# Transformer block: expert feed-forward, causal attention, routed experts and gated recurrence

A Trainium2 kernel in raw Bass, and a series of changes to it. Each change is traced through the code, then its result is given.

The kernel takes four batches of 512 tokens through an expert feed-forward, attention, a second feed-forward, a routed expert stage, a gated recurrence and another routed stage. Lists and one dict built in Python (`side`, `KEYS`, `nmisc`, `slots`, `plan_pe`) fix the step at which each engine issues each piece. Attention has 16 groups of four heads; each group has 11 P1 units, whose row maxima VectorE takes, and 11 P2 units, which ScalarE exponentiates, and all units rotate through the six PSUM banks `SL`. Before the recurrence, small projections and transposes share the bank `MB`, and the matmul of entry k of `nmisc` waits for k increments of `misc_free`. SP copies key rows from `krow` into three `kz` buffers and counts the copies on `kz_in`; semaphores order the engines against each other.

## The inputs

The reference program's inputs, by name, type and shape:

~~~text
L0_attn_in_features: float32 [4, 512, 128]
L0_attn_q_proj_weight: float32 [128, 128]
L0_attn_k_proj_weight: float32 [128, 128]
L0_attn_v_proj_weight: float32 [128, 128]
L0_attn_o_proj_weight: float32 [128, 128]
L0_ffn_gate_w: float32 [16, 128]
L0_ffn_gate_bias: float32 [16]
L0_ffn_Wg: float32 [16, 64, 128]
L0_ffn_Wu: float32 [16, 64, 128]
L0_ffn_Wd: float32 [16, 128, 64]
L0_ffn_Ws_g: float32 [128, 128]
L0_ffn_Ws_u: float32 [128, 128]
L0_ffn_Ws_d: float32 [128, 128]
L1_attn_Wa: float32 [128, 128]
L1_attn_Wx: float32 [128, 128]
L1_attn_ba: float32 [128]
L1_attn_bx: float32 [128]
L1_attn_Lam: float32 [128]
L1_ffn_wg: float32 [128, 8]
L1_ffn_w1: float32 [8, 128, 512]
L1_ffn_b1: float32 [8, 512]
L1_ffn_w2: float32 [8, 512, 128]
L1_ffn_b2: float32 [8, 128]
~~~

## The kernel

This version passes the check below. Parts that the changes do not touch are left out, as marked.

~~~python
from contextlib import ExitStack
import concourse.bass as bass
from concourse import mybir
F32 = mybir.dt.float32
F32R = mybir.dt.float32r
BF16 = mybir.dt.bfloat16
U32 = mybir.dt.uint32
ALU = mybir.AluOpType
ACT = mybir.ActivationFunctionType
X = mybir.AxisListType.X
XY = mybir.AxisListType.XY
P = 128
B, S = 4, 512
TB = S // P
NT = B * TB
E0, I0, G0, TOPG, TOPK = 16, 64, 4, 2, 4
NH, DH = 16, 8
HG = NH // 4
E1, H1 = 8, 512
CAP = B * S // E1
HC = H1 // P
R_TOK, R_GATE, R_MEAN, R_RSTD, ROW = P, P + 1, P + 2, P + 3, P + 4
EPS = 1e-5
BIG = 1e30
C_ID, C_TRI, C_MASK, C_ME, C_MG, C_NI8, C_E256, C_CQ, C_CK, C_KB, C_TOK = 0, 128, 256, 384, 896, 928, 936, 944, 945, 946, 947
C_N = 963
W_UNIT = (0, 1024, 2048)
W_GATE = 2304
W_N = 2320
Q_OFF, K_OFF, V_OFF, O_OFF, A_OFF, X_OFF, G_OFF, PJ_N = 0, 512, 1024, 1152, 1280, 1408, 1536, 1544
V_LAM, V_BA, V_BX, V_B1 = 0, 1, 2, 3
ST_F0, ST_AT, ST_F1, ST_M0, ST_RG, ST_M1 = range(6)
Q_UNITS = ([(0, 0, 4, P)] + [(1, h, 2, 2 * P) for h in (0, 2)] + [(2, h, 1, 3 * P) for h in range(4)] +
           [(3, h, 1, 4 * P) for h in range(4)])
K_UNITS = ([(0, h, 1, 4 * P) for h in range(4)] + [(1, h, 1, 3 * P) for h in range(4)] +
           [(2, h, 2, 2 * P) for h in (0, 2)] + [(3, 0, 4, P)])
UN = len(K_UNITS)
K_LAST = [max(n for n, u in enumerate(K_UNITS) if u[0] == k) for k in range(TB)]
def build(nc, x_in, wup, wdn, proj, w1, w2, vecs, bias0, b2, consts, out):
    ctx = ExitStack()
    with ctx:
        def sb(name, shape, dt=F32):
            return ctx.enter_context(nc.sbuf_tensor(name, shape, dt))
        def sem(name):
            return ctx.enter_context(nc.semaphore(name))
# ... lines 46 to 98 left out
        otok = [pair[:, 1024 + S * i:1024 + S * i + S].rearrange("p (t h c) -> p t h c", t=TB, h=NH) for i in range(2)]
        lg, ex, wt, we = (sb(n, [P, 2 * TB, E1]) for n in ("lg", "ex", "wt", "we"))
        t4 = sb("t4", [P, 7, 2 * TB])
        ohb = sb("ohb", [P, NT, E1], BF16)
        idx_s, idx_t = sb("idx_s", [P, NT], U32), sb("idx_t", [P, NT], U32)
        xd = sb("xd", [P, NT, ROW])
        xe = [sil[:, i, 0:CAP].rearrange("p (t d) -> p t d", d=P) for i in range(2)]
        dh, dl = ([x[i][:, 0:CAP] for i in range(2)] for x in (xh, xl))
        hT = [pair[:, 1024 * i:1024 * i + 1024].rearrange("p (c t) -> p c t", c=HC) for i in range(2)]
        eos = [act[:, i, 0:CAP].rearrange("p (t d) -> p t d", d=P) for i in range(2)]
        empty = sb("empty", [P, ROW])
        rr, ii = arena_f[:, 0:2048], arena_f[:, 2048:4096]
        xf = sb("xf", [P, B * S])
        aa = xn[:, :, :].rearrange("p t d -> p (t d)")
        c8, one = sb("c8", [P, 1]), sb("one", [P, 1])
        ps = ctx.enter_context(nc.psum_tensor("ps", [P, 8, 512], F32))
        GU = [ps[:, 2 * i:2 * i + 2, :] for i in range(2)]
        TRB = [ps[:, 4 + i, :] for i in range(2)]
        YB = ps[:, 6, :]
        MB = ps[:, 7, :]
        SL = [ps[:, i, :] for i in range(6)]
        disp = [nc.dram_tensor(f"disp{m}", (E1 * CAP, ROW), F32, kind="Internal").ap() for m in range(2)]
        x_mid = nc.dram_tensor("x_mid", (B * S, P), F32, kind="Internal").ap()
        tok_out = [x_mid, out]
        ident = cst[:, C_ID:C_ID + P]
        def bank(op):
            return MB if at[op] < first_rg or op[0] == "XT" else ps[:, 7 - (at[op] - first_rg) % 4, :]
        in_c, in_x, in_w, in_p, in_v = (sem(n) for n in ("in_c", "in_x", "in_w", "in_p", "in_v"))
        in_w1, in_w2, in_xr = sem("in_w1"), sem("in_w2"), sem("in_xr")
        zeroed = sem("zeroed")
        c_cast = sem("c_cast")
        presets = sem("presets")
        pool_own = sem("pool_own")
        w_hi, w_lo = sem("w_hi"), sem("w_lo")
        dve = sem("dve")
        ln_stat, ln_rstd, ln_xn = sem("ln_stat"), sem("ln_rstd"), sem("ln_xn")
        xt_hi, xt_lo = sem("xt_hi"), sem("xt_lo")
        misc, misc_free = sem("misc"), sem("misc_free")
        up_done, silu_done, mul_done, cw_done = sem("up_done"), sem("silu_done"), sem("mul_done"), sem("cw_done")
        tr_done, at_done, dn_done, y_read = sem("tr_done"), sem("at_done"), sem("dn_done"), sem("y_read")
        routed, sig_done = sem("routed"), sem("sig_done")
        p1_done, p2_done, pv_done = sem("p1_done"), sem("p2_done"), sem("pv_done")
        max_done, exp_done, tri_done, pv_read = sem("max_done"), sem("exp_done"), sem("tri_done"), sem("pv_read")
        kz_in = [sem(f"kz_in{i}") for i in range(3)]
        x_att = sem("x_att")
        o_hi, o_lo = sem("o_hi"), sem("o_lo")
        lg_sub, lg_exp = sem("lg_sub"), sem("lg_exp")
        oh_done, idx_done, scat = sem("oh_done"), sem("idx_done"), sem("scat")
        in_xd = [sem(f"in_xd{e}") for e in range(E1)]
        d_hi, up1, ha, hb, dn1, eo_done = (sem(n) for n in ("d_hi", "up1", "ha", "hb", "dn1", "eo_done"))
        eo_out = [sem(f"eo_out{i}") for i in range(2)]
        gat = [sem(f"gat{b}") for b in range(B)]
        eo_idx, xe_done, kept = sem("eo_idx"), sem("xe_done"), sem("kept")
        rg_mm, rg_sig, rg_a, rg_a2, rg_sq, rg_y = (sem(n) for n in ("rg_mm", "rg_sig", "rg_a", "rg_a2", "rg_sq", "rg_y"))
        lam_abs, lam_exp, lam_done = sem("lam_abs"), sem("lam_exp"), sem("lam_done")
        NG, NU, NF = B * HG, UN * B * HG, 3 * NT
        P_LAG, V_LAG = 14, 18
        STEPS = range(NU + V_LAG)
        side = {}
        def put(key, i, *op):
            side.setdefault((key, i), []).append(op)
        def front(key, i, st, b, steps):
            for n, name in steps:
                put(key, i + n, name, st, b)
        L0_FRONT = [(0, "S"), (2, "A"), (3, "T"), (5, "R"), (6, "r0"), (7, "r1"), (8, "r2"), (9, "r3"), (10, "r4")]
        L1_FRONT = [(0, "S"), (2, "A"), (3, "T"), (4, "R1"), (5, "m1"), (6, "C"), (7, "m2"), (7, "m3")]
        front("pre", 0, ST_F0, 0, L0_FRONT)
        for b in range(1, B):
            front("f0", 3 * TB * (b - 1), ST_F0, b, L0_FRONT)
        for i in range(-30, NU + V_LAG + 20):
            for name, every, shift, count in (("S", UN * HG, -30, B), ("A", UN * HG, -26, B), ("T", UN * HG, -23, B),
                                              ("V", UN * HG, -15, B), ("M", UN, P_LAG - 2, NG), ("Q", UN, -8, NG),
                                              ("K", UN, -6, NG), ("OT", UN, V_LAG + 12, NG),
                                              ("FT", UN * HG, V_LAG + 48, B), ("PO", UN * HG, V_LAG + 52, B)):
                n, rest = divmod(i - shift, every)
                if rest == 0 and 0 <= n < count:
                    if i < 0:
                        put("f0", NF + 2 + i // 2, name, ST_AT, n)
                    elif i < len(STEPS):
                        put("at", i, name, ST_AT, n)
                    else:
                        put("f1", (i - len(STEPS)) // 2, name, ST_AT, n)
        front("at", NU - 2, ST_F1, 0, L0_FRONT[:4] + [(6, "r0"), (7, "r1"), (8, "r2"), (9, "r3"), (10, "r4")])
        for b in range(1, B):
            front("f1", 3 * TB * (b - 1), ST_F1, b, L0_FRONT)
        for b in range(B - 1):
            front("f1", 3 * TB * b + 15, ST_M0, b, L1_FRONT)
        front("m0", 0, ST_M0, B - 1, L1_FRONT)
        RG_ORDER = ("S0 S1 A0 A1 S2 T0 T1 S3 G0 A2 A3 T2 G1 T3 G2 G3 I0 I1 I2 I3 E0 E1 E2 E3 H0 H1 Y0 H2 Y1 H3 "
                    "s0 s1 Y2 Y3 a0 a1 s2 t0 t1 s3 r0 a2 a3 m0 t2 c0 r2 n0 p0 m2 t3 c2 r3 n2 p2 m3 c3 n3 p3").split()
        NAMES = {"Y": "YT", "s": "S", "a": "A", "t": "T", "r": "R1", "m": "m1", "c": "C", "n": "m2", "p": "m3"}
        for i, (name, b) in enumerate(RG_ORDER):
            put("rg", i, NAMES.get(name, name), ST_M1 if name.islower() else ST_RG, int(b))
        def beside(key, i):
            return side.get((key, i), ())
        KEYS = [("pre", 11), ("f0", NF + 3), ("at", len(STEPS)), ("f1", NF + 3), ("m0", 8), ("rg", len(RG_ORDER)), ("m1", 0)]
        nmisc, plan_pe, slots, norms = [], [], [], []
        def use(*op):
            plan_pe.append(op)
            nmisc.append(op)
        for key, count in KEYS:
            for i in range(count):
                if key == "at" and i < NU:
                    slots.append(("P1", i))
                    plan_pe.append(("P1", 0, i))
                for op in beside(key, i):
                    if op[0] == "G":
                        plan_pe.append(op)
                    if op[0] == "S":
                        norms.append(op[1:])
                    if op[0] in ("T", "R", "R1", "C", "V", "Q", "K", "M", "OT", "FT", "PO", "YT"):
                        use(*op)
                if key in ("f0", "f1"):
                    if i < NF:
                        plan_pe.append(("up", int(key[1]), i))
                    if 2 <= i < NF + 2:
                        plan_pe.append(("tr", int(key[1]), i - 2))
                    if i >= 3:
                        plan_pe.append(("y", int(key[1]), i - 3))
                if key == "at":
                    if 0 <= i - P_LAG < NU:
                        slots.append(("P2", i - P_LAG))
                        plan_pe.append(("P2", 0, i - P_LAG))
                    g, n = divmod(i - V_LAG, UN)
                    if i >= V_LAG and n in K_LAST:
                        plan_pe.append(("PV", 0, TB * g + K_LAST.index(n)))
            if key in ("m0", "m1"):
                for e in range(-1, E1 + 1):
                    if e + 1 < E1:
                        use("XT", int(key[1]), e + 1)
                    if 0 <= e < E1:
                        plan_pe.append(("U1", int(key[1]), e))
                    if e >= 1:
                        plan_pe.append(("D1", int(key[1]), e - 1))
        at = {op: i for i, op in enumerate(nmisc)}
        first_rg = at["T", ST_RG, 0]
        ln = {op: i for i, op in enumerate(norms)}
        part = {op: 2 if op[0] == ST_M0 else op[1] % 2 for op in norms}
        C_CASTS = 5 + 2
        PRESETS = 1 + 1 + 2 + 2 + 1
        hi_at = {op: i for i, op in enumerate(op for op in nmisc if op[0] in "TQK")}
        block = ctx.enter_context(nc.Block())
        def tile(st, b, j):
            return xn[:, TB * b + j, :]
        def sum_unit(j):
            return TB * (j // UN) + K_UNITS[j % UN][0]
        def router_tiles(st, b):
            return slice(TB * b, TB * b + (2 * TB if (st, b) == (ST_M1, 0) else TB))
        def router_step(st, b):
            return b if st == ST_M0 else B + max(b - 1, 0)
        def norm_apply(engine, st, b):
            engine.wait_ge(ln_rstd, ln[st, b] + 1)
            for j in range(TB):
                x = xs[:, TB * b + j, :]
                ins = engine.tensor_scalar(tile(st, b, j), x[:, 0:P], x[:, R_MEAN:R_RSTD],
                                           x[:, R_RSTD:ROW], ALU.subtract, ALU.mult)
            ins.then_inc(ln_xn, 1)
        @block.sync
        def _(sp):
# ... lines 258 to 272 left out
            def key_rows(g):
                sp.wait_ge(misc_free, at["K", ST_AT, g] + 1)
                if g >= 3:
                    sp.wait_ge(p2_done, UN * (g - 2))
                for h in range(4):
                    r = slice(32 * h, 32 * h + 32)
                    sp.dma_start(kz[g % 3][r, h, :].bitcast(F32), krow[g % 2][r, :].bitcast(F32)).then_inc(kz_in[g % 3], 16)
            for g in range(NG):
                key_rows(g)
            sp.wait_ge(pv_done, TB * NG)
            sp.dma_start(stage, w1).then_inc(in_w1, 16)
            sp.dma_start(w2s, w2).then_inc(in_w2, 16)
            def by_token(dram, b):
                return dram[S * b:S * b + S, :].rearrange("(t p) d -> p t d", p=P)
            for m in range(2):
                for b in range(B):
                    if m == 0:
                        sp.wait_ge(y_read, NT + TB * (b + 1))
                    else:
                        sp.wait_ge(misc_free, at["YT", ST_RG, b] + 1)
                    sp.dma_start(by_token(tok_out[m], b), xs[:, TB * b:TB * b + TB, 0:P]).then_inc(kept, 16)
                for e in range(E1):
# ... lines 295 to 305 left out
        def _(pool):
# ... lines 307 to 310 left out
            def power(st, b):
                L = ln[st, b]
                pool.wait_ge(ln_stat, L + 1)
                pool.tensor_tensor(xs[:, TB * b:TB * b + TB, R_RSTD], veps[:, L % 2, :], mhalf[:, :],
                                   ALU.pow).then_inc(ln_rstd, 1)
            def square(b):
                sl = slice(S * b, S * b + S)
                pool.wait_ge(rg_a, b + 1)
                pool.tensor_tensor(rr[:, sl], aa[:, sl], aa[:, sl], ALU.mult).then_inc(rg_a2, 1)
# ... lines 320 to 329 left out
            def diagonal(j):
                _, _, nh, w = K_UNITS[j % UN]
                pool.wait_ge(exp_done, j + 1)
                d = pt[j % 8][:, 0:nh * w].rearrange("p (h q) -> p h q", h=nh)[:, :, 0:P]
                pool.affine_select(out=d, in_=d, compare_op=ALU.is_ge, fill=0.0, base=0,
                                   pattern=[[0, nh], [1, P]], channel_multiplier=-1).then_inc(tri_done, 1)
# ... lines 336 to 357 left out
            def besides(key, i):
                for name, st, b in beside(key, i):
# ... lines 360 to 365 left out
                    if name == "E":
                        square(b)
            for key, count in KEYS:
                for i in range(count):
                    besides(key, i)
                    if key in ("f0", "f1") and i < NF:
                        weigh(int(key[1]), i)
                    if key == "at" and 0 <= i - P_LAG < NU:
                        diagonal(i - P_LAG)
                if key == "pre":
                    pool.memset(arena_r[:, 0:6144].bitcast(F32), 0.0).then_inc(presets, 1)
# ... lines 377 to 386 left out
        def _(sc):
            def split_hi(dst, src, wait, value):
                sc.wait_ge(wait, value)
                sc.copy(dst, src).then_inc(w_hi, 1)
# ... lines 391 to 396 left out
            def hi(st, b):
                L = ln[st, b]
                sc.wait_ge(misc, at["T", st, b] + 1)
                rows_t = bank(("T", st, b))
                ins = sc.copy(xh[part[st, b]][:, :], rows_t)
                if st == ST_RG:
                    ins = sc.copy(xf[:, S * b:S * b + S], rows_t)
                ins.then_inc(xt_hi, 1)
            def scores(st, b):
                s = 0 if st == ST_F0 else 1
                sc.wait_ge(misc, at["R", st, b] + 1)
                if b or s:
                    sc.wait_ge(routed, B * s + b)
                sc.activation(sig[:, :], MB[:, 0:TB * E0], ACT.Sigmoid).then_inc(misc_free, 1)
            def silu(s, i):
                n = 3 * NT * s + i
                w = 512 if i % 3 < 2 else P
                sc.wait_ge(up_done, n + 1)
                if n >= 2:
                    sc.wait_ge(mul_done, n - 1)
                sc.activation(sil[:, n % 2, 0:w], GU[n % 2][:, 0, 0:w], ACT.Silu).then_inc(silu_done, 1)
            def evac(s, i):
                n = 3 * NT * s + i
                w = 512 if i % 3 < 2 else P
                sc.wait_ge(tr_done, n + 1)
                if n >= 2:
                    sc.wait_ge(dn_done, n - 1)
                sc.copy(actT[:, n % 2, 0:w], TRB[n % 2][:, 0:w]).then_inc(at_done, 1)
            def exp_unit(j):
                _, _, nh, w = K_UNITS[j % UN]
                k = slots.index(("P2", j))
                src = SL[k % 6].rearrange("p (h q) -> p h q", h=nh)[:, :, 0:w]
                sc.wait_ge(p2_done, j + 1)
                if j >= 8:
                    sc.wait_ge(pv_done, sum_unit(j - 8) + 1)
                sc.activation(pt[j % 8][:, 0:nh * w].rearrange("p (h q) -> p h q", h=nh), src, ACT.Exp,
                              scale=DH ** -0.5).then_inc(exp_done, 1)
            def besides(key, i):
                for name, st, n in beside(key, i):
# ... lines 436 to 440 left out
                    if name == "V":
# ... lines 442 to 444 left out
                        if n >= 2:
                            sc.wait_ge(pv_done, TB * HG * (n - 1))
                        sc.copy(va[n % 2][:, :, :, 0:DH],
                                MB.rearrange("p (t h c) -> p t h c", h=NH, c=DH)).then_inc(misc_free, 1)
                    if name == "Q":
                        sc.wait_ge(misc, at[op] + 1)
# ... lines 451 to 479 left out
            def sums(g):
                sc.wait_ge(pv_done, TB * g + TB)
                if g >= 2:
                    sc.wait_ge(misc, at["OT", ST_AT, g - 2] + 1)
                sc.copy(ots[g % 2], YB).then_inc(pv_read, 1)
            def moe(m):
                def relu(e):
                    n = E1 * m + e
                    sc.wait_ge(up1, n + 1)
                    if n >= 2:
                        sc.wait_ge(dn1, n - 1)
                    for c in range(2):
                        ins = sc.activation(hT[e % 2][:, c, :], GU[e % 2][:, 0, CAP * c:CAP * c + CAP], ACT.Relu,
                                            bias=vec[:, V_B1 + HC * e + c:V_B1 + HC * e + c + 1])
                    ins.then_inc(ha, 1)
                for e in range(-1, E1):
# ... lines 496 to 498 left out
                    if e >= 0:
                        relu(e)
            for key, count in KEYS:
                for i in range(count):
                    besides(key, i)
                    if key == "at" and i == 8:
# ... lines 505 to 516 left out
                    if key == "at":
                        if 0 <= i - P_LAG < NU:
                            exp_unit(i - P_LAG)
                        if i >= V_LAG and (i - V_LAG) % UN == UN - 1:
                            sums((i - V_LAG) // UN)
                if key in ("m0", "m1"):
                    moe(int(key[1]))
        @block.vector
        def _(v):
            steps = [0]
            def did(ins):
                steps[0] += 1
                ins.then_inc(dve, 1)
            def settle():
                v.wait_ge(dve, steps[0])
            def link(ins):
                did(ins)
                settle()
            v.memset(one[:, :], 1.0).then_inc(c_cast, 1)
            v.wait_ge(in_c, 16)
            v.tensor_copy(xs[:, :, R_TOK], cst[:, C_TOK:C_TOK + NT]).then_inc(c_cast, 1)
            def split_lo(dst, src, high, count):
                v.wait_ge(w_hi, count)
                v.tensor_tensor(dst, src, high.bitcast(F32), ALU.subtract).then_inc(w_lo, 1)
            def norm_stats(st, b):
                L = ln[st, b]
# ... lines 543 to 551 left out
            def half_in(st, b):
                L = ln[st, b]
                v.wait_ge(ln_xn, L + 1)
                sl = slice(TB * b, TB * b + TB)
                did(v.scalar_tensor_tensor(xs[:, sl, 0:P], xn[:, sl, :], 0.5, xs[:, sl, 0:P], ALU.mult, ALU.add))
            def lo(st, b):
                L = ln[st, b]
                v.wait_ge(xt_hi, hi_at["T", st, b] + 1)
                v.tensor_tensor(xl[part[st, b]][:, :], bank(("T", st, b)), xh[part[st, b]][:, :].bitcast(F32),
                                ALU.subtract).then_inc(misc_free, 1)
            def compare(cmp, vals, n, groups):
                other = vals.unsqueeze(2).broadcast_to([P, groups, n, n])
                own = vals.unsqueeze(3).broadcast_to([P, groups, n, n])
                did(v.tensor_tensor(cmp[:, :, :, 0, :], other, own, ALU.is_gt))
                did(v.tensor_tensor(cmp[:, :, :, 1, :], other, own, ALU.is_ge))
            def tally(cmp, n, mask, dst, groups):
                flat = cmp.rearrange("p t e a f -> p t (e a f)")
                link(v.tensor_tensor(flat, flat, mask.unsqueeze(1).broadcast_to([P, groups, 2 * n * n]), ALU.mult))
                did(v.tensor_reduce(dst, cmp.rearrange("p t e a f -> p (t e) (a f)"), X, ALU.add))
            def rank_of(cmp, vals, n, mask, dst, groups):
                compare(cmp, vals, n, groups)
                settle()
                tally(cmp, n, mask, dst, groups)
                settle()
# ... lines 576 to 582 left out
            def group_scores(st, b):
                v.wait_ge(misc_free, at["R", st, b] + 1)
                link(v.tensor_tensor(sf.rearrange("p (t e) -> p t e", e=E0), sig[:, :].rearrange("p (t e) -> p t e", e=E0),
                                     b0s[:, :].unsqueeze(1).broadcast_to([P, TB, E0]), ALU.add))
# ... lines 587 to 593 left out
            def group_mask():
                settle()
                rank_of(cmpg, gs.rearrange("p (t g) -> p t g", g=G0), G0, mgb[:, :], grk, TB)
                link(v.tensor_scalar(gmk, grk, float(TOPG), None, ALU.is_lt))
                did(v.tensor_scalar(t1, gmk, -1.0, BIG, ALU.add, ALU.mult))
                link(v.tensor_tensor(mq, q, gmk.unsqueeze(2).broadcast_to([P, ng, 4]), ALU.mult))
                did(v.tensor_tensor(mq, mq, t1.unsqueeze(2).broadcast_to([P, ng, 4]), ALU.add))
# ... lines 601 to 611 left out
            def mul(s, i):
                n = 3 * NT * s + i
                w = 512 if i % 3 < 2 else P
                v.wait_ge(silu_done, n + 1)
                if n >= 3:
                    v.wait_ge(tr_done, n - 2)
                v.tensor_tensor(act[:, n % 3, 0:w], sil[:, n % 2, 0:w], GU[n % 2][:, 1, 0:w], ALU.mult).then_inc(mul_done, 1)
            def add_y(s, t):
                v.wait_ge(dn_done, 3 * NT * s + 3 * t + 3)
                v.scalar_tensor_tensor(xs[:, t, 0:P], YB[:, 0:P], 0.5, xs[:, t, 0:P], ALU.mult, ALU.add).then_inc(y_read, 1)
            def max_unit(i):
                g, n = divmod(i, UN)
                q, h0, nh, w = Q_UNITS[n]
                src = SL[slots.index(("P1", i)) % 6].rearrange("p (h k) -> p h k", h=nh)[:, :, 0:w]
                v.wait_ge(p1_done, i + 1)
                if n == 0 and g >= 2:
                    v.wait_ge(misc, at["M", ST_AT, g - 2] + 1)
                dst = mpad[g % 2][:, q, :].rearrange("p (h c) -> p h c", h=4)[:, h0:h0 + nh, 24]
                v.tensor_reduce(dst, src, X, ALU.max, negate=True).then_inc(max_done, 1)
            def rows(name, g, dst, column):
                v.wait_ge(xt_hi, hi_at[name, ST_AT, g] + 1)
                v.scalar_tensor_tensor(dst, qkh[:, :].bitcast(F32), cst[:, column:column + 1], MB,
                                       ALU.mult, ALU.add).then_inc(misc_free, 1)
            def besides(key, i):
                for name, st, n in beside(key, i):
# ... lines 637 to 666 left out
                    if name == "M":
                        v.wait_ge(misc, at[op] + 1)
                        if n >= 2:
                            v.wait_ge(p2_done, UN * (n - 1))
                        v.tensor_tensor(qaug[n % 2][:, :], qraw[n % 2][:, :].bitcast(F32), MB,
                                        ALU.add).then_inc(misc_free, 1)
                    if name == "Q":
                        if n >= 2:
                            v.wait_ge(p1_done, UN * (n - 1))
                        rows("Q", n, qraw[n % 2][:, :], C_CQ)
                    if name == "K":
                        if n >= 2:
                            v.wait_ge(kz_in[(n - 2) % 3], 64 * ((n - 2) // 3 + 1))
                        rows("K", n, krow[n % 2][:, :], C_CK)
                    if name == "OT":
                        v.wait_ge(misc, at[op] + 1)
                        if n % HG == 0 and n >= 2 * HG:
                            v.wait_ge(misc, at["FT", ST_AT, n // HG - 2] + 1)
                        o = MB.rearrange("p (t h c) -> p t h c", t=TB, c=32)
                        link(v.reciprocal(orec[:, :, :], o[:, :, :, DH]))
                        hg = n % HG
                        v.tensor_tensor(otok[(n // HG) % 2][:, :, 4 * hg:4 * hg + 4, :], o[:, :, :, 0:DH],
                                        orec[:, :, :].unsqueeze(3).broadcast_to([P, TB, 4, DH]),
                                        ALU.mult).then_inc(misc_free, 1)
                    if name == "FT":
                        v.wait_ge(o_hi, n + 1)
                        v.tensor_tensor(ol_[:, :], MB, oh_[:, :].bitcast(F32), ALU.subtract).then_inc(misc_free, 1)
                    if name in ("PO", "YT"):
                        v.wait_ge(misc, at[op] + 1)
                        sl = slice(TB * n, TB * n + TB)
                        v.tensor_tensor(xs[:, sl, 0:P], xs[:, sl, 0:P], bank(op).rearrange("p (t d) -> p t d", d=P),
                                        ALU.add).then_inc(misc_free, 1)
                    if name == "I":
                        sl = slice(S * n, S * n + S)
# ... lines 701 to 709 left out
            def settle_xs(st, b):
                if st == ST_AT:
                    v.wait_ge(y_read, TB * (b + 1))
                if st == ST_F1:
                    v.wait_ge(misc_free, at["PO", ST_AT, b] + 1)
                if st == ST_M0:
                    v.wait_ge(y_read, NT + TB * (b + 1))
                if st == ST_RG:
                    v.wait_ge(gat[b], 16)
                if st == ST_M1:
                    v.wait_ge(misc_free, at["YT", ST_RG, b] + 1)
            t_mx, t_sm, t_wm, t_pos, t_base, t_slot, t_off = (t4[:, n, :] for n in range(7))
            def router(st, b):
                bl = router_tiles(st, b)
                w = bl.stop - bl.start
                return bl, w, [P, w, E1], lambda x: x[:, 0:w].unsqueeze(2).broadcast_to([P, w, E1])
            def first_choice(st, b):
# ... lines 727 to 731 left out
                v.wait_ge(lg_sub, router_step(st, b) + 1)
                v.engine_nop().then_inc(misc_free, 1)
                ni = cst[:, C_NI8:C_NI8 + E1].unsqueeze(1).broadcast_to(wide)
                link(v.scalar_tensor_tensor(wt[:, 0:w, :], lg[:, 0:w, :], 0.0, ni, ALU.is_ge, ALU.mult))
# ... lines 736 to 741 left out
            def gates(st, b):
                bl, w, wide, each = router(st, b)
                v.wait_ge(lg_exp, router_step(st, b) + 1)
                link(v.tensor_reduce(t_sm[:, 0:w], ex[:, 0:w, :], X, ALU.add))
                link(v.reciprocal(t_sm[:, 0:w], t_sm[:, 0:w]))
                did(v.tensor_scalar(xs[:, bl, R_GATE], t_sm[:, 0:w], 0.5, None, ALU.mult))
            def positions(st, b):
# ... lines 749 to 751 left out
                link(v.tensor_tensor(wt[:, 0:w, :], before, ohb[:, bl, :], ALU.mult))
                v.engine_nop().then_inc(misc_free, 1)
                link(v.tensor_reduce(t_pos[:, 0:w], wt[:, 0:w, :], X, ALU.add))
                did(v.tensor_tensor(t_slot[:, 0:w], t_pos[:, 0:w], t_base[:, 0:w], ALU.add))
                link(v.tensor_scalar(t_off[:, 0:w], t_pos[:, 0:w], float(CAP), 2.0 * E1 * CAP, ALU.is_ge, ALU.mult))
                v.tensor_tensor(idx_s[:, bl], t_off[:, 0:w], t_slot[:, 0:w], ALU.add).then_inc(idx_done, 1)
            def moe(m):
# ... lines 759 to 793 left out
                for e in range(-1, E1 + 2):
                    if e + 1 < E1:
                        v.wait_ge(d_hi, E1 * m + e + 2)
                        v.tensor_tensor(dl[(e + 1) % 2][:, :], MB[:, 0:CAP], dh[(e + 1) % 2][:, :].bitcast(F32),
                                        ALU.subtract).then_inc(misc_free, 1)
                    if e + 2 < E1:
                        rows_in(e + 2)
# ... lines 801 to 807 left out
            def magnitude():
                v.wait_ge(in_v, 48)
                link(v.tensor_scalar(neg, lam, -1.0, None, ALU.mult))
                v.tensor_tensor(mag, lam, neg, ALU.max).then_inc(lam_abs, 1)
# ... lines 812 to 831 left out
            for i in range(4, 11):
                besides("pre", i)
            for key, count in KEYS[1:]:
                for i in range(count):
                    if key == "at" and i < NU:
                        max_unit(i)
# ... lines 838 to 855 left out
        def _(pe):
            def three(dst, ah, al, bh, bl, start=True, stop=True):
                pe.matmul(dst, ah, bh, start=start, stop=False)
                pe.matmul(dst, al, bh, start=False, stop=False)
                return pe.matmul(dst, ah, bl, start=False, stop=stop)
            def free_bank(op):
                k = at[op]
                if k == first_rg:
                    pe.wait_ge(eo_done, E1)
                if k >= first_rg + 4 and op[0] != "XT":
                    pe.wait_ge(misc_free, k - 3)
                elif k:
                    pe.wait_ge(misc_free, k)
            def T(st, b):
                L = ln[st, b]
                free_bank(("T", st, b))
                pe.wait_ge(ln_xn, L + 1)
                for j in range(TB):
                    ins = pe.transpose(bank(("T", st, b))[:, P * j:P * j + P], tile(st, b, j), ident)
                ins.then_inc(misc, 1)
            def R(st, b):
                L = ln[st, b]
                free_bank(("R", st, b))
                for j in range(TB):
                    sl = slice(P * j, P * j + P)
                    ins = three(MB[:, E0 * j:E0 * j + E0], xh[part[st, b]][:, sl], xl[part[st, b]][:, sl],
                                wuh[:, W_GATE:W_N], wul[:, W_GATE:W_N])
                ins.then_inc(misc, 1)
            def up(s, i):
                st = ST_F1 if s else ST_F0
                n = 3 * NT * s + i
                t, k = divmod(i, 3)
                b, j = divmod(t, TB)
                L = ln[st, b]
                w = 512 if k < 2 else P
                sl = slice(P * j, P * j + P)
                if n >= 2:
                    pe.wait_ge(mul_done, n - 1)
                if s == 1 and i < 2:
                    pe.wait_ge(max_done, NU)
                    pe.wait_ge(exp_done, NU)
                for h in range(2):
                    c = slice(W_UNIT[k] + w * h, W_UNIT[k] + w * h + w)
                    ins = three(GU[n % 2][:, h, 0:w], xh[part[st, b]][:, sl], xl[part[st, b]][:, sl], wuh[:, c], wul[:, c])
                ins.then_inc(up_done, 1)
            def tr(s, i):
                n = 3 * NT * s + i
                k = i % 3
                t = i // 3
                if k < 2:
                    pe.wait_ge(cw_done, 2 * NT * s + 2 * t + k + 1)
                else:
                    pe.wait_ge(mul_done, n + 1)
                if n >= 2:
                    pe.wait_ge(at_done, n - 1)
                for c in range(4 if k < 2 else 1):
                    ins = pe.transpose(TRB[n % 2][:, P * c:P * c + P], act[:, n % 3, P * c:P * c + P], ident)
                ins.then_inc(tr_done, 1)
            def y(s, i):
                n = 3 * NT * s + i
                t, k = divmod(i, 3)
                pe.wait_ge(at_done, n + 1)
                if k == 0 and NT * s + t:
                    pe.wait_ge(y_read, NT * s + t)
                if k == 0 and s == 1 and t == 0:
                    pe.wait_ge(pv_read, NG)
                for c in range(4 if k < 2 else 1):
                    ins = pe.matmul(YB[:, 0:P], actT[:, n % 2, P * c:P * c + P], wds[:, 4 * k + c, :],
                                    start=(k == 0 and c == 0), stop=(k == 2))
                ins.then_inc(dn_done, 1)
            def V(st, b):
                free_bank(("V", st, b))
                for j in range(TB):
                    sl = slice(P * j, P * j + P)
                    ins = three(MB[:, sl], xh[part[st, b]][:, sl], xl[part[st, b]][:, sl], pjh[:, V_OFF:V_OFF + P], pjl[:, V_OFF:V_OFF + P])
                ins.then_inc(misc, 1)
            def QK(name, st, g):
                b = g // HG
                free_bank((name, st, g))
                o = (Q_OFF if name == "Q" else K_OFF) + P * (g % HG)
                three(MB, pjh[:, o:o + P], pjl[:, o:o + P], xh[part[st, b]][:, :], xl[part[st, b]][:, :]).then_inc(misc, 1)
            def M(st, g):
                free_bank(("M", st, g))
                pe.wait_ge(max_done, UN * (g + 1))
                for q in range(TB):
                    ins = pe.transpose(MB[:, P * q:P * q + P], mpad[g % 2][:, q, :], ident)
                ins.then_inc(misc, 1)
            def slot(op):
                k = slots.index(op)
                if k >= 6:
                    name, n = slots[k - 6]
                    pe.wait_ge(max_done if name == "P1" else exp_done, n + 1)
                return SL[k % 6]
            def P1(_, i):
                g, n = divmod(i, UN)
                q, h0, nh, w = Q_UNITS[n]
                if i == 0:
                    pe.wait_ge(mul_done, NF)
                    pe.wait_ge(at_done, NF)
                    pe.wait_ge(y_read, NT)
                if n == 0:
                    pe.wait_ge(misc_free, at["K", ST_AT, g] + 1)
                    pe.wait_ge(kz_in[g % 3], 64 * (g // 3 + 1))
                dst = slot(("P1", i))
                step = S // nh
                for h in range(nh):
                    o = step * h
                    pe.matmul(dst[:, o:o + w], qraw[g % 2][:, P * q:P * q + P], kz[g % 3][:, h0 + h, 0:w],
                              start=True, stop=False)
                    ins = pe.matmul(dst[:, o + w - P:o + w], identb[:, :], maskb[:, :], start=False, stop=True)
                ins.then_inc(p1_done, 1)
            def P2(_, i):
                g, n = divmod(i, UN)
                k, h0, nh, w = K_UNITS[n]
                if n == 0:
                    pe.wait_ge(misc_free, at["M", ST_AT, g] + 1)
                dst = slot(("P2", i))
                step = S // nh
                for h in range(nh):
                    ins = pe.matmul(dst[:, step * h:step * h + w], kz[g % 3][:, h0 + h, P * k:P * k + P],
                                    qaug[g % 2][:, S - w:S], start=True, stop=True)
                ins.then_inc(p2_done, 1)
            def PV(_, i):
                g, k = divmod(i, TB)
                b, hg = divmod(g, HG)
                w = S - P * k
                if k == 0 and g:
                    pe.wait_ge(pv_read, g)
                if k == 0 and hg == 0:
                    pe.wait_ge(misc_free, at["V", ST_AT, b] + 1)
                pe.wait_ge(tri_done, UN * g + K_LAST[k] + 1)
                for n, (tile_, h0, nh, _) in enumerate(K_UNITS):
                    for h in range(nh if tile_ == k else 0):
                        r = 32 * (h0 + h)
                        ins = pe.matmul(YB[r:r + 32, P * k:S], va[b % 2][:, k, 4 * hg + h0 + h, :],
                                        pt[(UN * g + n) % 8][:, w * h:w * h + w], start=(k == 0), stop=(k == TB - 1),
                                        tile_position=(0, r))
                ins.then_inc(pv_done, 1)
            def OT(st, g):
                free_bank(("OT", st, g))
                pe.wait_ge(pv_read, g + 1)
                for q in range(TB):
                    ins = pe.transpose(MB[:, P * q:P * q + P], ots[g % 2][:, P * q:P * q + P], ident)
                ins.then_inc(misc, 1)
            def FT(st, b):
                free_bank(("FT", st, b))
                for q in range(TB):
                    ins = pe.transpose(MB[:, P * q:P * q + P],
                                       otok[b % 2][:, q, :, :].rearrange("p h c -> p (h c)"), ident)
                ins.then_inc(misc, 1)
            def PO(st, b):
                free_bank(("PO", st, b))
                o = slice(O_OFF, O_OFF + P)
                for j in range(TB):
                    sl = slice(P * j, P * j + P)
                    ins = three(MB[:, sl], oh_[:, sl], ol_[:, sl], pjh[:, o], pjl[:, o])
                ins.then_inc(misc, 1)
            def R1(st, b):
                L = ln[st, b]
                free_bank(("R1", st, b))
                tiles = router_tiles(st, b)
                pe.wait_ge(misc_free, at["T", st, tiles.stop // TB - 1] + 1)
                for t in range(tiles.start, tiles.stop):
                    n = part[st, t // TB]
                    sl = slice(P * (t % TB), P * (t % TB) + P)
                    o = E1 * (t - tiles.start)
                    ins = three(bank(("R1", st, b))[:, o:o + E1], xh[n][:, sl], xl[n][:, sl],
                                pjh[:, G_OFF:G_OFF + E1], pjl[:, G_OFF:G_OFF + E1])
                ins.then_inc(misc, 1)
            def C(st, b):
                free_bank(("C", st, b))
                pe.wait_ge(oh_done, router_step(st, b) + 1)
# ... lines 1028 to 1038 left out
            def XT(m, e):
                free_bank(("XT", m, e))
                pe.wait_ge(xe_done, E1 * m + e + 1)
                for t in range(CAP // P):
                    ins = pe.transpose(MB[:, P * t:P * t + P], xe[e % 2][:, t, :], ident)
                ins.then_inc(misc, 1)
            def U1(m, e):
                n = E1 * m + e
                pe.wait_ge(misc_free, at["XT", m, e] + 1)
                if n >= 2:
                    pe.wait_ge(ha, n - 1)
# ... lines 1050 to 1070 left out
            def G(st, b):
                pe.wait_ge(misc_free, at["T", ST_RG, b] + 1)
                if b >= 2:
                    pe.wait_ge(rg_sig, b - 1)
                for k, o in ((0, A_OFF), (1, X_OFF)):
                    ins = three(GU[b % 2][:, k, :], pjh[:, o:o + P], pjl[:, o:o + P], xh[part[st, b]][:, :], xl[part[st, b]][:, :])
                ins.then_inc(rg_mm, 1)
            def YT(st, b):
                free_bank(("YT", ST_RG, b))
                pe.wait_ge(rg_y, b + 1)
                for j in range(TB):
                    c = S * b + P * j
                    ins = pe.transpose(bank(("YT", st, b))[:, P * j:P * j + P], rr[:, c:c + P], ident)
                ins.then_inc(misc, 1)
            pe.wait_ge(in_c, 16)
            STEP = {"T": T, "R": R, "up": up, "tr": tr, "y": y, "V": V, "M": M, "P1": P1, "P2": P2, "PV": PV, "OT": OT,
# ... lines 1087 to 1118 left out
def kernel(**inputs):
# ... lines 1120 to 1129 left out
    def heads(w):
        w = w.T.reshape(P, NH, 1, DH)
        return np.concatenate([w, w, w, np.zeros_like(w)], 2).reshape(P, NH * 32)
# ... lines 1133 to 1143 left out
    for name, v in laid.items():
        v = np.ascontiguousarray(v)
        arrays[f"in_{name}"] = v
        args.append(nc.dram_tensor(f"in_{name}", v.shape, mybir.dt.from_np(v.dtype), kind="ExternalInput").ap())
    out = nc.dram_tensor("out_x", (B * S, P), F32, kind="ExternalOutput").ap()
# ... lines 1149 to 1152 left out
~~~

## The check

Each version is built for the chip and then run in the instruction-level simulator with its race detector on. The run must end, and the outputs must be finite and agree with the reference within bounds. A version can fail by a data race (a PSUM bank conflict among them), a semaphore race, a deadlock, NaN or inf, wrong values, a read of memory that it has not written, or a refusal by the build. The simulator fills memory that was never written with NaN and refuses most reads of bytes that still belong to an earlier tile.

## Change 1, to the kernel above

~~~diff
--- before.py
+++ after.py
@@ -167,8 +167,8 @@
             front("f0", 3 * TB * (b - 1), ST_F0, b, L0_FRONT)
         for i in range(-30, NU + V_LAG + 20):
             for name, every, shift, count in (("S", UN * HG, -30, B), ("A", UN * HG, -26, B), ("T", UN * HG, -23, B),
-                                              ("V", UN * HG, -15, B), ("M", UN, P_LAG - 2, NG), ("Q", UN, -8, NG),
-                                              ("K", UN, -6, NG), ("OT", UN, V_LAG + 12, NG),
+                                              ("V", UN * HG, -15, B), ("M", UN, P_LAG - 2, NG), ("Q", UN, -6, NG),
+                                              ("K", UN, -8, NG), ("OT", UN, V_LAG + 13, NG),
                                               ("FT", UN * HG, V_LAG + 48, B), ("PO", UN * HG, V_LAG + 52, B)):
                 n, rest = divmod(i - shift, every)
                 if rest == 0 and 0 <= n < count:
@@ -954,7 +954,7 @@
                     pe.wait_ge(at_done, NF)
                     pe.wait_ge(y_read, NT)
                 if n == 0:
-                    pe.wait_ge(misc_free, at["K", ST_AT, g] + 1)
+                    pe.wait_ge(misc_free, at["Q", ST_AT, g] + 1)
                     pe.wait_ge(kz_in[g % 3], 64 * (g // 3 + 1))
                 dst = slot(("P1", i))
                 step = S // nh
~~~

The change moves K two steps earlier, Q two later and OT one later, and makes P1 wait for misc_free at Q instead of K. Two things are to be checked: whether P1's waits on misc_free and kz_in cover the writes of both qraw and kz, and whether each OT, the last group's included, still fills otok before the FT of its batch.

K of group g is placed at step 11g - 8 and Q at 11g - 6, so K1 and Q1 are entries 12 and 13 of `nmisc`. Before the recurrence, entry k's matmul waits in `free_bank` for k increments of `misc_free`. P1 unit 11 now waits for 14 increments, and the fourteenth comes from the `rows` instruction that writes `qraw[1]`. Its `kz_in[1]` wait asks for 64, all four copies of `key_rows(1)`, which began after the thirteenth increment, K1's. So `qraw` and `kz` are both written before the read.

OT of group n sits at 11n + 31, and the last groups of the batches fall on 64, 108, 152 and 196. FT sits at 66, 110, 154 and 198. The last pair lies past the 194 attention steps and maps through `(i - len(STEPS)) // 2` to steps 1 and 2 of f1, so that OT still comes first in `nmisc`. FT's `free_bank` waits for every earlier entry's increment, and OT's increment is attached to the multiply that fills `otok`. Each FT therefore reads four complete groups.

Verdict: it passes the check.

Result: the version passed the check.

## Change 2, to the kernel above

~~~diff
--- before.py
+++ after.py
@@ -954,7 +954,7 @@
                     pe.wait_ge(at_done, NF)
                     pe.wait_ge(y_read, NT)
                 if n == 0:
-                    pe.wait_ge(misc_free, at["K", ST_AT, g] + 1)
+                    pe.wait_ge(misc_free, at["Q", ST_AT, g] + 1)
                     pe.wait_ge(kz_in[g % 3], 64 * (g // 3 + 1))
                 dst = slot(("P1", i))
                 step = S // nh
~~~

The change makes the first P1 of each group wait for misc_free at Q instead of at K, with the order of Q before K unchanged. Two things are to be checked: whether the kz_in wait by itself implies that K's rows have been written to krow and copied to kz, and whether the misc_free count for Q is reached only after qraw is written.

Q of group g is at step 11g - 8 and K at 11g - 6, so Q1 and K1 are entries 12 and 13 of `nmisc`. `key_rows(1)` starts with `sp.wait_ge(misc_free, at["K", ST_AT, g] + 1)`, 14 increments, and then issues four copies of 16. P1 unit 11 waits for `kz_in[1]` at 64, the total of all four; the Trainium skill's page "DMA: Bandwidth & Descriptors" says the full increment means the data has landed. The next user of that semaphore, `key_rows(4)`, waits for `p2_done` of group 1, which follows this P1 on the PE, so none of its counts can stand in. The `kz_in` wait implies both `krow` and `kz`.

The `misc_free` wait is now 13. Before the recurrence, entry k's matmul waits for k increments, so K1's matmul needs 13 before it runs, and K1's own increment follows that matmul. The thirteenth can only be Q1's, attached in `rows` to the `scalar_tensor_tensor` that writes `qraw[1]`. That write is therefore complete when P1 passes.

Verdict: it passes the check.

Result: the version passed the check.

## Change 3, to the kernel above

~~~diff
--- before.py
+++ after.py
@@ -167,8 +167,8 @@
             front("f0", 3 * TB * (b - 1), ST_F0, b, L0_FRONT)
         for i in range(-30, NU + V_LAG + 20):
             for name, every, shift, count in (("S", UN * HG, -30, B), ("A", UN * HG, -26, B), ("T", UN * HG, -23, B),
-                                              ("V", UN * HG, -15, B), ("M", UN, P_LAG - 2, NG), ("Q", UN, -8, NG),
-                                              ("K", UN, -6, NG), ("OT", UN, V_LAG + 12, NG),
+                                              ("V", UN * HG, -15, B), ("M", UN, P_LAG - 2, NG), ("Q", UN, -5, NG),
+                                              ("K", UN, -7, NG), ("OT", UN, V_LAG + 12, NG),
                                               ("FT", UN * HG, V_LAG + 48, B), ("PO", UN * HG, V_LAG + 52, B)):
                 n, rest = divmod(i - shift, every)
                 if rest == 0 and 0 <= n < count:
~~~

The change moves Q three steps later and K one step earlier, so that K precedes Q, and leaves P1's waits as they are. Two things are to be checked: whether in every group P1's waits, with the PE's earlier ones, cover the write of qraw by rows, and whether the hi_at counts on xt_hi keep qkh intact until rows has read it.

K of group g is at step 11g - 7 and Q at 11g - 5, so K1 and Q1 are entries 12 and 13 of `nmisc`. Group 0 has the extra waits under `if i == 0`; group 1 has none. Its first unit, P1 11, waits for `at["K", ST_AT, g] + 1`, 13 increments, then for `kz_in[1]`, whose copies waited for the same 13, then in `slot` for `max_done` at 6.

VectorE issues `max_unit(5)` in step 5 and the `rows` of Q1 in step 6, so the sixth count of `max_done` precedes that write. On the PE, Q1's matmul is in step 6, steps 7 to 10 add only P1 units waiting for `max_done` 2 to 5, and M0 comes in step 12. Nothing ahead of unit 11 on the PE awaits the fourteenth increment, so unit 11 can read `qraw[1]` before `rows` has written it.

`hi_at` is built from `nmisc`, so Q1's `rows` waits for `xt_hi` at 9 in the new order. Q1's matmul waits for K1's `rows`, and ScalarE waits for that matmul on `misc`, so `qkh` is intact. The unordered access is `qraw[1]`.

Verdict: it fails with a data race.

Result: the version failed with a data race.

~~~text
RaceCondition: Single-core race (core 0)
READ(qraw1) without proper synchronization with prior op WRITE(qraw1) which is DVE instruction #255, but this READ is only synchronized with DVE instructions through #253.
Prior Instruction I-3065 : DVE TensorScalarPtr wait:S[xt_hi]>=9 out=[dt.float32r@qraw1_set:[[512, 128], [1, 512]]] in=[dt.float32@qkh_set:[[512, 128], [1, 512]], dt.float32@cst_set+944:[[963, 128], [1, 1]], dt.float32@ps_set+3584:[[4096, 128], [1, 512]]] op0=AluOpType.mult reverse0=False op1=AluOpType.add reverse1=False apply_transpose=False is_tensor_scalar_addr=False is_scalar_tensor_tensor=True is_tensor_tensor_scan=False negate_second_output=False  update:S[misc_free]++1
[cut]
~~~

## Change 4, to the kernel above

~~~diff
--- before.py
+++ after.py
@@ -166,9 +166,9 @@
         for b in range(1, B):
             front("f0", 3 * TB * (b - 1), ST_F0, b, L0_FRONT)
         for i in range(-30, NU + V_LAG + 20):
-            for name, every, shift, count in (("S", UN * HG, -30, B), ("A", UN * HG, -26, B), ("T", UN * HG, -23, B),
-                                              ("V", UN * HG, -15, B), ("M", UN, P_LAG - 2, NG), ("Q", UN, -8, NG),
-                                              ("K", UN, -6, NG), ("OT", UN, V_LAG + 12, NG),
+            for name, every, shift, count in (("S", UN * HG, -30, B), ("A", UN * HG, -27, B), ("T", UN * HG, -23, B),
+                                              ("V", UN * HG, -15, B), ("M", UN, P_LAG - 2, NG), ("Q", UN, -6, NG),
+                                              ("K", UN, -9, NG), ("OT", UN, V_LAG + 12, NG),
                                               ("FT", UN * HG, V_LAG + 48, B), ("PO", UN * HG, V_LAG + 52, B)):
                 n, rest = divmod(i - shift, every)
                 if rest == 0 and 0 <= n < count:
~~~

The change moves A one step earlier, K three steps earlier and Q two later, so that K precedes Q, and leaves P1's waits as they are. Two things are to be checked: whether A at its new step still follows the power that signals ln_rstd, and whether in every group P1's waits, with the PE's earlier ones, cover the write of qraw by rows.

S is at 44b - 30 and A at 44b - 27: steps 14 and 17 for batch 1, and steps 35 and 36 of f0 for batch 0. `norm_apply` opens with `engine.wait_ge(ln_rstd, ln[st, b] + 1)`, and `power` signals that semaphore from the instruction that writes `R_RSTD`. A still follows its power.

K of group g is at 11g - 9 and Q at 11g - 6, so K1 is entry 12 of `nmisc` in step 2 and Q1 is entry 13 in step 5. P1 unit 11, the first of group 1, waits for `at["K", ST_AT, g] + 1`, 13 increments, and for `kz_in[1]`, whose copies in `key_rows(1)` waited for those same 13. Its `slot` adds `max_done` at 6.

On VectorE `max_unit(i)` opens each attention step below `NU`, so `max_unit(5)` gives the sixth count before the `rows` of Q1 in that step. The PE's units 6 to 10 wait for `max_done` 1 to 5, and the next `misc_free` wait above 13 belongs to M0 in step 12. The increment of Q1's `rows` is awaited nowhere ahead of unit 11 on the PE, so unit 11's matmul reads `qraw[1]` with no order against its write.

Verdict: it fails with a data race.

Result: the version failed with a data race.

~~~text
RaceCondition: Single-core race (core 0)
READ(qraw1) without proper synchronization with prior op WRITE(qraw1) which is DVE instruction #254, but this READ is only synchronized with DVE instructions through #253.
Prior Instruction I-3063 : DVE TensorScalarPtr wait:S[xt_hi]>=9 out=[dt.float32r@qraw1_set:[[512, 128], [1, 512]]] in=[dt.float32@qkh_set:[[512, 128], [1, 512]], dt.float32@cst_set+944:[[963, 128], [1, 1]], dt.float32@ps_set+3584:[[4096, 128], [1, 512]]] op0=AluOpType.mult reverse0=False op1=AluOpType.add reverse1=False apply_transpose=False is_tensor_scalar_addr=False is_scalar_tensor_tensor=True is_tensor_tensor_scan=False negate_second_output=False  update:S[misc_free]++1
[cut]
~~~
